# A change to a kernel

A Trainium2 kernel in raw Bass. Each change is traced through the code before it is run; then its result is given, and at the end why.

## The inputs

The reference program's inputs, by name, type and shape:

~~~text
x: float32 [16, 128, 128]
ctx_1024: float32 [16, 128, 128]
L0_xattn_igate_w: float32 [8, 384]
L0_xattn_igate_b: float32 [8]
L0_xattn_fgate_w: float32 [8, 384]
L0_xattn_fgate_b: float32 [8]
L0_xattn_ln_scale: float32 [128]
L0_ffn_k0: bool [256, 512]
L0_ffn_k1: bool [512, 512]
L0_ffn_k2: bool [512, 128]
L0_ffn_s0: float32 []
L0_ffn_s1: float32 []
L0_ffn_s2: float32 []
~~~

## The kernel

This version passes the check below. Parts that the changes do not touch are left out, as marked.

~~~python
from contextlib import ExitStack
import concourse.bass as bass
from concourse import mybir
F32 = mybir.dt.float32
F16 = mybir.dt.float16
BF16 = mybir.dt.bfloat16
U8 = mybir.dt.uint8
ALU = mybir.AluOpType
ACT = mybir.ActivationFunctionType
B, S, D = 16, 128, 128
NH = 8
DH = D // NH
GB = 4
# ... lines 14 to 25 stand in the diff
TOK = FG * S
XR = 3 * GB
# ... lines 28 to 34 stand in the diff
W0_SCALE = 2.0 ** -4
W1_SCALE = 2.0 ** -9
# ... lines 37 to 42 stand in the diff
    return tuple([(i, m) for i, m in part if 0 <= i < NF] for part in (early, late))
SUMS = [at for n in range(SLOTS) for part in ffn_of_slot(n) for at in part]
# ... lines 45 to 49 left out
def xattn_ffn(nc, x, ctx_in, igate_w, igate_b, fgate_w, fgate_b, ln_scale, k0, k1, k2, s0, s1, s2, running_max, out):
    with ExitStack() as stack:
        def sb(name, shape, dt=F32):
            return stack.enter_context(nc.sbuf_tensor(name, shape, dt))
        def ps(name, shape, dt=F32):
            return stack.enter_context(nc.psum_tensor(name, shape, dt))
        def sem(name):
            return stack.enter_context(nc.semaphore(name))
        ident = sb("ident", [128, 128])
        ident16 = sb("ident16", [128, 128], F16)
# ... lines 60 to 62 left out
        bias_in = sb("bias_in", [NH, 2])
# ... lines 64 to 71 stand in the diff
        k0_in = sb("k0_in", [128, 2, F], U8)
# ... lines 73 to 101 stand in the diff
        oT = sb("oT", [128, 2, 2, S])
# ... lines 103 to 114 left out
        x2T = sb("x2T", [128, 2, 2, TOK], F16)
# ... lines 116 to 125 stand in the diff
        x_loaded = [sem(f"x_loaded{g}") for g in range(NG)]
        gatew_loaded = sem("gatew_loaded")
        ffnw_loaded = sem("ffnw_loaded")
# ... lines 129 to 131 left out
        ident_ready = sem("ident_ready")
# ... lines 133 to 139 stand in the diff
        ffns_ready = sem("ffns_ready")
        w02_ready = sem("w02_ready")
        w1_ready = sem("w1_ready")
        q_stats = sem("q_stats")
        q_rstd = sem("q_rstd")
        xn_ready = sem("xn_ready")
        vals_ready = sem("vals_ready")
# ... lines 147 to 153 stand in the diff
        max_ready = sem("max_ready")
        m_ready = sem("m_ready")
        a_turned = sem("a_turned")
        a_ready = sem("a_ready")
        a_taken = sem("a_taken")
        am_turned = sem("am_turned")
# ... lines 160 to 169 stand in the diff
        oT_ready = sem("oT_ready")
        o_turned = sem("o_turned")
        o_read = sem("o_read")
# ... lines 173 to 191 left out
        def group_rows(dram, g):
# ... lines 193 to 206 stand in the diff
        def store(sp, f):
            sp.wait_ge(out_ready, f + 1)
# ... lines 209 to 212 left out
        def _(sp):
            def load_x(g):
                sp.dma_start(xs[:, GB * g:GB * (g + 1)], group_rows(x, g)).then_inc(x_loaded[g], 16)
            def load_ctx(g):
                sp.dma_start(cs_in[:, GB * g:GB * (g + 1)], group_rows(ctx_in, g)).then_inc(ctx_loaded[g], 16)
            for half in range(2):
                part = slice(2 * half, 2 * half + 2)
                sp.dma_start(xs[:, part], x[part].rearrange("b s d -> s b d")).then_inc(x0_loaded[half], 16)
            for n, bias in enumerate((igate_b, fgate_b)):
# ... lines 222 to 330 stand in the diff
                        h = 4 * half + i
                        last = pe.matmul(pO[32 * i:32 * i + VW, half], vals[:, n // GB % 2, n % GB, h],
                                         cmat[:, n % 2, h], start=True, stop=True)
                last.then_inc(pv_ready, 1)
            def turn_o(n):
                pe.wait_ge(oT_ready, n + 1)
                for half in range(2):
                    last = pe.transpose(pO[:, 2 + half], oT[:, n % 2, half], ident[:, :])
                last.then_inc(o_turned, 1)
# ... lines 340 to 346 stand in the diff
                pe.wait_ge(x2_low, n + 1)
                for part in range(2):
                    last = pe.transpose(x2_turns[:, f % 2, part, S * j:S * (j + 1)], x2p[:, n % 2, part], ident16[:, :])
# ... lines 350 to 355 stand in the diff
                        pe.wait_ge(out_ready, f_before + 1)
# ... lines 357 to 370 left out
                for u in range(FU):
# ... lines 372 to 380 left out
                    else:
                        pe.wait_ge(w1_ready, FT)
                        for k in range(FT):
                            if u == 0 and k % FU == 0:
                                pe.wait_ge(ffn_low, hidden_to(f, k // FU))
                            for part in range(2):
                                last = pe.matmul(bank[:, u], w1[:, k, columns], h1[:, k, part],
                                                 start=(k == 0 and part == 0), stop=(k == FT - 1 and part == 1))
# ... lines 389 to 395 stand in the diff
            for part in range(3):
                last = pe.transpose(pF[0][0:D, 0, 2 * NH * part:2 * NH * (part + 1)], gate_rows[:, D * part:D * (part + 1)],
                                    ident[0:2 * NH, 0:2 * NH])
# ... lines 399 to 459 stand in the diff
            def step(ins):
                own[0] += 1
                ins.then_inc(act_own, 1)
                act.wait_ge(act_own, own[0])
# ... lines 464 to 478 stand in the diff
                act.wait_ge(ffns_ready, 1)
                act.wait_ge(ffnw_loaded, 16 * 3)
# ... lines 481 to 515 stand in the diff
                               maxb[:, g % 2, j].rearrange("p h s -> p (h s)"), ACT.Exp, scale=-1.0).then_inc(exp_ready, 1)
            def take_o(n):
                act.wait_ge(pv_ready, n + 1)
                if n >= 2:
                    act.wait_ge(o_turned, n - 1)
                act.copy(oT[:, n % 2], pO[:, 0:2]).then_inc(oT_ready, 1)
# ... lines 522 to 533 left out
            def take_x2T(f):
                act.wait_ge(x2_turned, FG * (f + 1))
                if f >= 2:
                    act.wait_ge(ffn_sums, sums_to(f - 2, LAST // 2 - 1))
                act.copy(x2T[:, f % 2], x2_turns[:, f % 2]).then_inc(x2T_ready, 1)
            def high(f, m):
                if m == LAST:
                    return
                act.wait_ge(ffn_sums, sums_to(f, m))
                act.activation(hidden(f, m, 0), ffn_place(f, m), ACT.Relu).then_inc(ffn_high, 1)
            act.preload_act_table_set("natural_log_exp_and_others")
            act.dma_start(cs_in[:, 0:GB], group_rows(ctx_in, 0)).then_inc(ctx_loaded[0], 16)
            act.dma_start(gate_rows[0:NH, :], igate_w).then_inc(gatew_loaded, 16)
            act.dma_start(gate_rows[NH:2 * NH, :], fgate_w).then_inc(gatew_loaded, 16)
# ... lines 548 to 594 stand in the diff
            def mark(ins):
                own[0] += 1
                ins.then_inc(dve_own, 1)
                return own[0]
            def step(ins):
                dve.wait_ge(dve_own, mark(ins))
            def q_statistics(n):
                if n >= B:
                    return None
                if n < GB:
# ... lines 605 to 618 stand in the diff
                    after = q_statistics(n + 1) if n + 1 < first + count else None
                    q_moments(n, at)
                    at = after
            def norm_q(n):
                if n >= B:
# ... lines 624 to 633 stand in the diff
                    norm_q(n)
            def gate_scans(g):
                dve.wait_ge(f_ln_ready, g + 1)
                dve.wait_ge(f_neg_ready, g + 1)
                dve.wait_ge(gates_ready, 2 * g + 2)
                if g >= 1:
                    dve.wait_ge(m_ready, g)
                step(dve.tensor_tensor_scan(cumf[:, :], f_neg[:, :], f_ln[:, :], 0.0, ALU.add, ALU.add))
                if g >= 1:
                    dve.wait_ge(am_turned, g)
# ... lines 644 to 673 stand in the diff
            def normalizer_1(n):
# ... lines 675 to 681 stand in the diff
                return mark(dve.scalar_tensor_tensor(out=den[:, n % 2], in0=by_head(n)[:, :, ONE], scalar=EPS,
# ... lines 683 to 725 left out
            def low(f, m):
                if m == LAST:
# ... lines 728 to 730 left out
                    dve.scalar_tensor_tensor(out=outb[:, f % 2].rearrange("p j d -> p (j d)"), in0=ffn_place(f, m)[:, 0],
                                             scalar=s_work[:, 7:8],
                                             in1=x1[:, FG * f % XR:FG * f % XR + FG].rearrange("p j d -> p (j d)"),
                                             op0=ALU.mult, op1=ALU.add).then_inc(out_ready, 1)
                    return
# ... lines 736 to 744 stand in the diff
            q_span(0, 2)
# ... lines 746 to 753 left out
            norm_q(3)
# ... lines 755 to 773 stand in the diff
                behind_2 = 0 <= n - 2 < B
                for f, m in before:
                    low(f, m)
# ... lines 777 to 792 stand in the diff
                    at = normalizer_2(n - 1, at)
# ... lines 794 to 798 left out
                    x_moments(n - 2, x_at)
# ... lines 800 to 806 stand in the diff
                    low(f, m)
# ... lines 808 to 814 stand in the diff
            def step(ins):
                own[0] += 1
                ins.then_inc(pool_own, 1)
                pool.wait_ge(pool_own, own[0])
# ... lines 819 to 828 stand in the diff
            def take_values(n):
                if n >= B:
                    return
                g, j = divmod(n, GB)
                if j == 0:
                    pool.wait_ge(ctx_loaded[g], 16)
# ... lines 835 to 852 stand in the diff
                e = n % 2
# ... lines 854 to 875 left out
            def ffn_scalars():
# ... lines 877 to 882 left out
                step(pool.tensor_scalar(s_work[:, 6:7], s_work[:, 1:2], -W1_SCALE, None, ALU.mult))
# ... lines 884 to 908 stand in the diff
            pool.affine_select(out=never[:, :], in_=never[:, :], compare_op=ALU.is_ge, fill=NEVER, base=0,
                               pattern=[[1, S]], channel_multiplier=-1).then_inc(never_ready, 1)
# ... lines 911 to 932 stand in the diff
        'L0_xattn_ln_scale', 'L0_ffn_k0', 'L0_ffn_k1', 'L0_ffn_k2', 'L0_ffn_s0', 'L0_ffn_s1', 'L0_ffn_s2']
# ... lines 934 to 943 left out
    running_max = nc.dram_tensor("running_max", [NG, 128, S], F32, kind="Internal").ap()
# ... lines 945 to 948 left out
~~~

## The check

Each version is built for the chip and then run in the instruction-level simulator with its race detector on. The run must end, and the outputs must be finite and agree with the reference within bounds. A version can fail by a data race, a semaphore race, a deadlock, NaN or inf, wrong values, a read of memory that it has not written, or a refusal by the build. The simulator fills memory that was never written with NaN and refuses most reads of bytes that still belong to an earlier tile.

## Change 1, to the kernel above

~~~diff
--- before.py
+++ after.py
@@ -14,12 +14,12 @@
 NG = B // GB
 FG = 2
 NF = B // FG
-FFN_LAG = 5
+FFN_LAG = 4
 SLOTS = B + FFN_LAG + 2
 F = 512
 FT = F // 128
 FU = 2
-FB = 3
+FB = 2
 LAST = 2 * FT // FU
 VW = 32
 ONE = DH
@@ -28,7 +28,8 @@
 LN_EPS = 1e-5
 EPS = 1e-6
 LOWEST = -3.0e38
-DIRECT = GB
+DIRECT = 2
+LEAD = 3
 NEVER = 1e30
 QK_SCALE = 1.0 / DH ** 0.5
 X2_SCALE = 2.0 ** 12
@@ -37,6 +38,8 @@
 OUT_SCALE = 8.0 / (X2_SCALE * W0_SCALE * W1_SCALE)
 def spread_to(n):
     return sum(i >= DIRECT for i in range(n % (2 * GB), n + 1, 2 * GB))
+C_TURN, X_TURN = (2, 4, 6, 8), (3, 5, 7, 9)
+C_OUT, X_OUT = (2, 3, 5, 7), (2, 4, 6, 8)
 def ffn_of_slot(n):
     f, r = divmod(n - FFN_LAG, FG)
     early, late = (([(f - 1, 3)], [(f, 0), (f, 1)]), ([(f - 1, LAST)], [(f, 2)]))[r]
@@ -64,8 +67,8 @@
         gate_b = sb("gate_b", [128, 3])
         lns = sb("lns", [128, D])
         never = sb("never", [128, S], BF16)
-        head_parts = sb("head_parts", [128, 2, NH // 2])
-        head_rows = sb("head_rows", [128, NH // 2])
+        head_parts = sb("head_parts", [128, NH // 2])
+        head_rows = sb("head_rows", [128, 2])
         minus_half = sb("minus_half", [128, 2])
         s_in = sb("s_in", [128, 3])
         s_work = sb("s_work", [128, 8])
@@ -73,29 +76,29 @@
         k1_in = sb("k1_in", [128, FT, F], U8)
         k2_in = sb("k2_in", [128, FT, D], U8)
         w0 = sb("w0", [128, F], F16)
-        w0_less = sb("w0_less", [128, F], F16)
         w1 = sb("w1", [128, FT, F], F16)
         w2 = sb("w2", [128, FT, D], F16)
         xs = sb("xs", [128, B, D])
         cs_in = sb("cs_in", [128, B, D])
         vals = sb("vals", [128, 2, GB, NH, VW])
-        xn = sb("xn", [128, 2 * GB, D])
-        st_q = sb("st_q", [128, 2 * GB, 6])
-        mv_q = sb("mv_q", [128, 2 * GB, 2])
-        ve_q = sb("ve_q", [128, 2 * GB])
-        rs_q = sb("rs_q", [128, 2 * GB])
-        qcT = sb("qcT", [128, 2, GB, 2, S])
-        q_heads = sb("q_heads", [128, 2, GB, NH // 2, S])
+        xn = sb("xn", [128, B, D])
+        st_q = sb("st_q", [128, B, 6])
+        mv_q = sb("mv_q", [128, B, 2])
+        ve_q = sb("ve_q", [128, B])
+        rs_q = sb("rs_q", [128, B])
+        qcT = sb("qcT", [128, B, 2, S])
+        q_heads = sb("q_heads", [128, B, 2, S])
         f_neg = sb("f_neg", [128, S])
         f_abs = sb("f_abs", [128, S])
         f_exp = sb("f_exp", [128, S])
         f_ln = sb("f_ln", [128, S])
         cumf = sb("cumf", [128, S])
         a_row = sb("a_row", [128, S])
-        max_row = sb("max_row", [128, 2, S])
+        max_row = sb("max_row", [128, NG, S])
         m_row = sb("m_row", [128, S])
-        aT = sb("aT", [128, 2, GB, VW])
-        em = sb("em", [128, 2, GB, VW])
+        a_first = sb("a_first", [128, DIRECT, VW])
+        aT = sb("aT", [128, NG, GB, VW])
+        em = sb("em", [128, NG, GB, VW])
         maxb = sb("maxb", [128, 2, GB, NH, S])
         dmat = sb("dmat", [128, 2, NH, S])
         cmat = sb("cmat", [128, 2, NH, S])
@@ -116,10 +119,9 @@
         h1 = sb("h1", [128, FT, 2, TOK], F16)
         h2 = sb("h2", [128, FT, 2, TOK], F16)
         outb = sb("outb", [128, 2, FG, D])
-        pG = ps("pG", [128, 4, S])
-        pS = ps("pS", [128, NH, S])
+        pS = ps("pS", [128, NH // 2, 4 * S])
         pO = ps("pO", [128, 4, S])
-        pX = ps("pX", [128, NH // 2, S])
+        pX = ps("pX", [128, 4, S])
         pF = [ps(f"pF{i}", [128, 2, TOK], F32) for i in range(FB)]
         ctx_loaded = [sem(f"ctx_loaded{g}") for g in range(NG)]
         x0_loaded = [sem(f"x0_loaded{i}") for i in range(2)]
@@ -133,7 +135,6 @@
         never_ready = sem("never_ready")
         head_rows_ready = sem("head_rows_ready")
         consts_ready = sem("consts_ready")
-        q_heads_cleared = [sem(f"q_heads_cleared{p}") for p in range(2)]
         cleared = sem("cleared")
         gatew_turned = sem("gatew_turned")
         gatew_ready = sem("gatew_ready")
@@ -147,7 +148,7 @@
         turned = sem("turned")
         turned_out = sem("turned_out")
         q0_out = sem("q0_out")
-        q0_spread = sem("q0_spread")
+        heads_ready = sem("heads_ready")
         gates_ready = sem("gates_ready")
         f_neg_ready = sem("f_neg_ready")
         f_ln_ready = sem("f_ln_ready")
@@ -160,10 +161,10 @@
         am_ready = sem("am_ready")
         max_stored = sem("max_stored")
         max_spread = [[sem(f"max_spread{p}{j}") for j in range(GB)] for p in range(2)]
-        heads_spread = [sem(f"heads_spread{p}") for p in range(2)]
         scores_ready = sem("scores_ready")
         exp_ready = sem("exp_ready")
         direct_spread = sem("direct_spread")
+        direct_read = sem("direct_read")
         placed = sem("placed")
         c_ready = sem("c_ready")
         pv_ready = sem("pv_ready")
@@ -193,14 +194,19 @@
             return dram[GB * g:GB * (g + 1)].rearrange("b s d -> s b d")
         def ffn_place(f, m):
             return pF[SUMS.index((f, m)) % FB][:, :]
-        def direct_place(i, half):
-            if i % 2 == 1 and half == 1:
-                return pX[:, :]
-            bank = pF[2 if i % 2 else half]
-            return bank[:, :].rearrange("p a (h s) -> p (a h) s", s=S)
+        def pf_rows(bank):
+            return pF[bank][:, :].rearrange("p a (h s) -> p (a h) s", s=S)
+        def direct_place(half):
+            return pf_rows(half)
+        def scores_place(r):
+            return pS[:, r, 0:2 * S]
+        def ctx_place(g):
+            return pS[:, (0, 3)[g]].rearrange("p (j s) -> p j s", s=S) if g < 2 else pf_rows(0)
+        def gate_place(g, n):
+            return pS[:, 1 + n, 0:S] if g == 0 else pX[:, n] if g == 1 else pf_rows(1)[:, n]
+        def am_place(g, n):
+            return pX[:, n] if g == 0 else pX[:, 2 + n] if g == 1 else pf_rows(1)[:, 2 + n]
         x2_turns = pX[:, :].rearrange("p h s -> p (h s)").bitcast(F16).rearrange("p (f r t) -> p f r t", f=2, r=2)
-        def gate_place(g, n):
-            return pX[:, 0] if g == 0 and n == 0 else pG[:, n]
         def hidden(f, m, part):
             tile = FU * m % FT
             return (h1 if m < LAST // 2 else h2)[:, tile:tile + FU, part]
@@ -222,109 +228,94 @@
                 sp.dma_start(bias_in[:, n:n + 1], bias.rearrange("(h a) -> h a", a=1)).then_inc(gatew_loaded, 16)
             load_x(1)
             load_ctx(1)
+            load_x(2)
+            load_ctx(2)
+            load_x(3)
+            load_ctx(3)
             for k_dram, k_in in ((k0, k0_in), (k1, k1_in), (k2, k2_in)):
                 sp.dma_start(k_in[:, :, :], k_dram.rearrange("(c p) n -> p c n", p=128)).then_inc(ffnw_loaded, 16)
-            def spread_heads(g):
-                sp.wait_ge(q_heads_cleared[g % 2], 1)
-                if g == 0:
-                    sp.wait_ge(turned_out, 1)
-                    sp.wait_ge(q0_out, 1)
-                else:
-                    sp.wait_ge(turned_out, 2 * (g + 1))
-                if g >= 2:
-                    sp.wait_ge(scores_ready, GB * (g - 1))
-                first = 1 if g == 0 else 0
-                for h in range(NH):
-                    sp.dma_start(q_heads[DH * h:DH * (h + 1), g % 2, first:, h % 4],
-                                 qcT[DH * h:DH * (h + 1), g % 2, first:, 0]).then_inc(heads_spread[g % 2], 16)
-            def store_max(g):
+            for g in range(NG):
                 sp.wait_ge(max_ready, g + 1)
-                sp.dma_start(running_max[g], max_row[:, g % 2, :]).then_inc(max_stored, 16)
-            spread_heads(0)
-            load_x(2)
-            load_x(3)
-            load_ctx(2)
-            load_ctx(3)
-            for g in range(1, NG):
-                spread_heads(g)
-                store_max(g)
+                sp.dma_start(running_max[g], max_row[:, g]).then_inc(max_stored, 16)
             for f in range(NF):
                 store(sp, f)
             for p in range(2):
                 sp.wait_ge(out_stored[p], 16 * (NF // 2))
         @block.tensor
         def _(pe):
-            def turn_ctx(g, place):
+            def turn_ctx(g):
+                pe.wait_ge(ctx_loaded[g], 16)
+                if g == 2:
+                    pe.wait_ge(direct_read, 2 * DIRECT)
+                if g == 3:
+                    pe.wait_ge(turned_out, X_OUT[2])
                 for j in range(GB):
-                    last = pe.transpose(place[:, j], cs_in[:, GB * g + j], ident[:, :])
+                    last = pe.transpose(ctx_place(g)[:, j], cs_in[:, GB * g + j], ident[:, :])
                 last.then_inc(turned, 1)
             def turn_xn(first, count, place):
+                pe.wait_ge(xn_ready, first + count)
                 for j in range(count):
-                    last = pe.transpose(place[:, j], xn[:, (first + j) % (2 * GB)], ident[:, :])
+                    last = pe.transpose(place[:, j], xn[:, first + j], ident[:, :])
                 last.then_inc(turned, 1)
-            def turn_late_ctx(g):
-                pe.wait_ge(ctx_loaded[g], 16)
-                pe.wait_ge(am_ready, g)
-                turn_ctx(g, pG)
             def turn_late_xn(g):
-                pe.wait_ge(xn_ready, GB * (g + 1))
-                pe.wait_ge(turned_out, 2 * g + 1)
-                turn_xn(GB * g, GB, pG)
+                if g == 1:
+                    pe.wait_ge(am_ready, 1)
+                else:
+                    pe.wait_ge(turned_out, C_OUT[g])
+                turn_xn(GB * g, GB, pX if g == 1 else pf_rows(0))
             def gates(g):
                 if g == 0:
                     pe.wait_ge(gatew_ready, 1)
                     pe.wait_ge(q0_out, 1)
-                    pe.wait_ge(turned_out, 2)
-                else:
-                    pe.wait_ge(turned_out, 2 * (g + 1))
-                if g == 1:
-                    pe.wait_ge(am_ready, 1)
+                pe.wait_ge(turned_out, X_OUT[g])
+                if g == 2:
+                    pe.wait_ge(direct_read, 2 * DIRECT)
+                if g == 3:
+                    pe.wait_ge(am_ready, 3)
                 for n in (1, 0):
                     for part, w in ((1, wkv), (0, wq)):
                         for j in range(GB):
-                            last = pe.matmul(gate_place(g, n)[32 * j:32 * j + VW], w[:, n, :], qcT[:, g % 2, j, part],
+                            last = pe.matmul(gate_place(g, n)[32 * j:32 * j + VW], w[:, n, :], qcT[:, GB * g + j, part],
                                              start=(part == 1), stop=(part == 0))
                     last.then_inc(gates_ready, 1)
             def turn_am(g):
                 pe.wait_ge(m_ready, g + 1)
-                pe.transpose(pG[:, 2], a_row[:, :], ident[:, :])
-                pe.transpose(pG[:, 3], m_row[:, :], ident[:, :]).then_inc(am_turned, 1)
-            def spread_never(i):
-                if i >= 2:
-                    pe.wait_ge(exp_ready, i - 1)
+                pe.transpose(am_place(g, 0), a_row[:, :], ident[:, :])
+                pe.transpose(am_place(g, 1), m_row[:, :], ident[:, :]).then_inc(am_turned, 1)
+            def spread_max(i, half):
+                if i == 0:
+                    pe.wait_ge(never_ready, 1)
                 else:
-                    pe.wait_ge(never_ready, 1)
-                for half in range(2):
-                    pe.matmul(direct_place(i, half), ident16[:, :], never[:, :].unsqueeze(1).broadcast_to([128, 4, S]),
-                              start=True, stop=False)
-            def spread_max(i, half):
+                    pe.wait_ge(direct_read, 2 * (i - 1) + half + 1)
+                pe.matmul(direct_place(half), ident16[:, :], never[:, :].unsqueeze(1).broadcast_to([128, 4, S]),
+                          start=True, stop=False)
                 if i == 0:
                     pe.wait_ge(max_ready, 1)
                 for h in range(4 * half, 4 * half + 4):
                     row = 32 * i + h
-                    last = pe.matmul(direct_place(i, half)[:, h % 4], ident[:, row:row + 1].broadcast_to([128, 128]),
+                    last = pe.matmul(direct_place(half)[:, h % 4], ident[:, row:row + 1].broadcast_to([128, 128]),
                                      max_row[:, 0], start=False, stop=(h % 4 == 3))
                 last.then_inc(direct_spread, 1)
             def scores(n):
-                g, j = divmod(n, GB)
+                g = n // GB
                 if n == 0:
-                    pe.wait_ge(q0_spread, 1)
-                    pe.wait_ge(turned_out, 3)
-                elif n == 1 or j == 0:
-                    pe.wait_ge(heads_spread[g % 2], 16 * NH * (g // 2 + 1))
-                if n >= 1:
+                    pe.wait_ge(turned_out, C_OUT[1])
+                    pe.wait_ge(a_ready, 1)
+                else:
                     pe.wait_ge(c_ready, 2 * n)
-                for half in range(2):
-                    rows = slice(64 * half, 64 * (half + 1))
-                    last = pe.matmul(pS[:, 4 * half:4 * half + 4].rearrange("p h s -> p (h s)"), qcT[rows, g % 2, j, 1],
-                                     q_heads[rows, g % 2, j].rearrange("p h s -> p (h s)"), start=True, stop=True)
+                if n % GB == 0:
+                    pe.wait_ge(heads_ready, g + 1)
+                for r in range(NH // 2):
+                    rows = slice(32 * r, 32 * (r + 1))
+                    last = pe.matmul(scores_place(r), qcT[rows, n, 1], q_heads[rows, n].rearrange("p e s -> p (e s)"),
+                                     start=True, stop=True)
                 last.then_inc(scores_ready, 1)
             def weigh(n):
                 pe.wait_ge(vals_ready, n + 1)
                 if n >= 1:
                     pe.wait_ge(o_read, n)
                 else:
-                    pe.wait_ge(turned_out, 4)
+                    pe.wait_ge(turned_out, 1)
                 for half in range(2):
                     pe.wait_ge(c_ready, 2 * n + (half + 1 if n == 0 else 2))
                     for i in range(4):
@@ -340,7 +331,7 @@
             def turn_x2(n):
                 f, j = divmod(n, FG)
                 if n == 0:
-                    pe.wait_ge(exp_ready, DIRECT)
+                    pe.wait_ge(am_ready, 2)
                 if j == 0 and f >= 1:
                     pe.wait_ge(x2T_ready, f)
                 pe.wait_ge(x2_high, n + 1)
@@ -350,6 +341,10 @@
                 last.then_inc(x2_turned, 1)
             def ffn(f, m):
                 at = SUMS.index((f, m))
+                if at == 0:
+                    pe.wait_ge(turned_out, X_OUT[3])
+                if at == 1:
+                    pe.wait_ge(am_ready, 4)
                 if at >= FB:
                     f_before, m_before = SUMS[at - FB]
                     if m_before == LAST:
@@ -389,7 +384,7 @@
                 last.then_inc(ffn_sums, 1)
             def keep_busy(products):
                 for _ in range(products):
-                    pe.matmul(pF[FB - 1][:, 0, 0:128], ident[:, :], ident[:, :], start=True, stop=True)
+                    pe.matmul(pF[1][:, 0, 0:128], ident[:, :], ident[:, :], start=True, stop=True)
             pe.wait_ge(ident_ready, 1)
             keep_busy(8)
             pe.wait_ge(gatew_loaded, 16 * 4)
@@ -399,61 +394,53 @@
             for j in range(GB):
                 last = pe.matmul(pF[0][32 * j:32 * j + VW, 0, 6 * NH:6 * NH + 2], ident[0:NH, 0:VW], bias_in[:, :], start=True, stop=True)
             last.then_inc(gatew_turned, 1)
-            pe.wait_ge(xn_ready, 2)
             turn_xn(0, 2, pO)
-            pe.wait_ge(ctx_loaded[0], 16)
-            turn_ctx(0, pG)
-            pe.wait_ge(xn_ready, GB)
+            turn_ctx(0)
             turn_xn(2, 2, pX)
             keep_busy(2)
             gates(0)
-            spread_never(0)
-            pe.wait_ge(ctx_loaded[1], 16)
-            turn_ctx(1, pS)
+            turn_ctx(1)
             keep_busy(4)
             pe.wait_ge(a_ready, 1)
-            pe.transpose(pG[:, 2], a_row[:, :], ident[:, :]).then_inc(a_turned, 1)
+            pe.transpose(am_place(0, 0), a_row[:, :], ident[:, :]).then_inc(a_turned, 1)
             spread_max(0, 0)
             spread_max(0, 1)
             pe.wait_ge(m_ready, 1)
             pe.wait_ge(a_taken, 1)
-            pe.transpose(pG[:, 3], m_row[:, :], ident[:, :]).then_inc(am_turned, 1)
+            pe.transpose(am_place(0, 1), m_row[:, :], ident[:, :]).then_inc(am_turned, 1)
             scores(0)
-            spread_never(1)
             spread_max(1, 0)
             spread_max(1, 1)
-            pe.wait_ge(xn_ready, 2 * GB)
-            pe.wait_ge(turned_out, 1)
-            turn_xn(GB, GB, pO)
+            turn_late_xn(1)
             gates(1)
             for n in range(SLOTS):
-                g, k = divmod(n, GB)
-                prepare = n < B and g + 1 < NG
                 early, late = ffn_of_slot(n)
-                if prepare and k == 0 and n > 0:
-                    gates(g + 1)
                 if 0 < n < B:
                     scores(n)
-                if prepare and (k == 1 and g > 0 or n == 2):
-                    turn_am(g + 1)
-                if k == 3 and g + 2 < NG:
-                    turn_late_ctx(g + 2)
+                if n == 1:
+                    turn_ctx(2)
+                    turn_am(1)
+                if n == 2:
+                    gates(2)
+                if n == 3:
+                    turn_am(2)
+                    gates(3)
+                if n == 4:
+                    turn_am(3)
                 if 0 <= n - 1 < B:
                     weigh(n - 1)
-                if 0 <= n - 4 < B:
-                    turn_x2(n - 4)
-                if k == 3 and g + 2 < NG:
-                    turn_late_xn(g + 2)
+                if 0 <= n - 3 < B:
+                    turn_x2(n - 3)
+                if n == 2:
+                    turn_ctx(3)
                 for f, m in early:
                     ffn(f, m)
                 if 0 <= n - 1 < B:
                     turn_o(n - 1)
+                if n in (1, 2):
+                    turn_late_xn(n + 1)
                 for f, m in late:
                     ffn(f, m)
-                if n + 2 < DIRECT:
-                    spread_never(n + 2)
-                    spread_max(n + 2, 0)
-                    spread_max(n + 2, 1)
         @block.scalar
         def _(act):
             own = [0]
@@ -464,15 +451,16 @@
             def turn_out(at, out, place):
                 act.wait_ge(turned, at)
                 act.copy(out, place).then_inc(turned_out, 1)
-            def turn_out_late(g):
-                act.wait_ge(scores_ready, GB * (g - 1))
-                turn_out(2 * g + 2, qcT[:, g % 2, :, 1], pG[:, :])
+            def ctx_out(g):
+                turn_out(C_TURN[g], qcT[:, GB * g:GB * (g + 1), 1], ctx_place(g))
+            def xn_out(g):
+                turn_out(X_TURN[g], qcT[:, GB * g:GB * (g + 1), 0], pX[:, :] if g == 1 else pf_rows(0))
             def gate_logs(g):
                 act.wait_ge(gates_ready, 1 if g == 0 else 2 * (g + 1))
                 if g >= 1:
                     act.wait_ge(max_ready, g)
-                act.activation(f_neg[:, :], pG[:, 1], ACT.Relu, bias=gate_b[:, 2:3], scale=-1.0).then_inc(f_neg_ready, 1)
-                step(act.activation(f_abs[:, :], pG[:, 1], ACT.Abs, bias=gate_b[:, 1:2]))
+                act.activation(f_neg[:, :], gate_place(g, 1), ACT.Relu, bias=gate_b[:, 2:3], scale=-1.0).then_inc(f_neg_ready, 1)
+                step(act.activation(f_abs[:, :], gate_place(g, 1), ACT.Abs, bias=gate_b[:, 1:2]))
                 step(act.activation(f_exp[:, :], f_abs[:, :], ACT.Exp, scale=-1.0))
                 act.activation(f_ln[:, :], f_exp[:, :], ACT.Ln, bias=1.0).then_inc(f_ln_ready, 1)
             def ffn_weights_1(k):
@@ -481,35 +469,24 @@
                 act.activation(w1[:, k], k1_in[:, k], ACT.Identity, bias=s_work[:, 6:7],
                                scale=s_work[:, 5:6]).then_inc(w1_ready, 1)
             def take_m(g):
-                e = em[:, g % 2].rearrange("p j h -> p (j h)")
-                step(act.activation(e, pG[:, 3], ACT.Exp, scale=-1.0))
+                e = em[:, g].rearrange("p j h -> p (j h)")
+                step(act.activation(e, am_place(g, 1), ACT.Exp, scale=-1.0))
                 act.activation(e, e, ACT.Copy, bias=EPS).then_inc(am_ready, 1)
             def gate_out(g):
                 act.wait_ge(am_turned, g + 1)
-                if g >= 2:
-                    act.wait_ge(o_read, GB * (g - 1))
-                    act.wait_ge(placed, GB * (g - 2))
-                else:
-                    act.wait_ge(exp_ready, 2)
-                act.activation(aT[:, g % 2].rearrange("p j h -> p (j h)"), pG[:, 2], ACT.Copy, scale=-1.0)
+                act.activation(aT[:, g].rearrange("p j h -> p (j h)"), am_place(g, 0), ACT.Copy,
+                               scale=-1.0).then_inc(a_taken, 1)
                 take_m(g)
             def decay_direct(n, half):
-                if half == 0 and n >= 2:
-                    act.wait_ge(c_ready, 2 * (n - 1))
                 act.wait_ge(direct_spread, 2 * n + half + 1)
                 for h in range(4 * half, 4 * half + 4):
-                    last = act.activation(dmat[:, n % 2, h], direct_place(n, half)[:, h % 4], ACT.Exp,
-                                          bias=aT[:, 0, n, h:h + 1], scale=-1.0)
-                if half == 1:
-                    last.then_inc(exp_ready, 1)
+                    last = act.activation(dmat[:, n % 2, h], direct_place(half)[:, h % 4], ACT.Exp,
+                                          bias=a_first[:, n, h:h + 1], scale=-1.0)
+                last.then_inc(direct_read, 1)
             def decay(n):
-                if n >= B:
+                if not DIRECT <= n < B:
                     return
                 g, j = divmod(n, GB)
-                if n < DIRECT:
-                    decay_direct(n, 0)
-                    decay_direct(n, 1)
-                    return
                 act.wait_ge(max_spread[g % 2][j], 16 * spread_to(n))
                 act.wait_ge(c_ready, 2 * (n - 1))
                 act.activation(dmat[:, n % 2].rearrange("p h s -> p (h s)"),
@@ -548,47 +525,54 @@
             act.dma_start(lns[:, :], ln_scale.rearrange("(a d) -> a d", a=1).broadcast_to([128, D])).then_inc(lns_loaded, 16)
             for i, s in enumerate((s0, s1, s2)):
                 act.dma_start(s_in[:, i:i + 1], s.rearrange("(a d) -> a d", a=1).broadcast_to([128, 1])).then_inc(ffns_loaded, 16)
-            turn_out(1, qcT[:, 0, 0:2, 0], pO[:, 0:2])
-            turn_out(2, qcT[:, 0, :, 1], pG[:, :])
+            turn_out(1, qcT[:, 0:2, 0], pO[:, 0:2])
+            ctx_out(0)
             act.wait_ge(gatew_ready, 1)
             gate_logs(0)
-            turn_out(4, qcT[:, 1, :, 1], pS[:, 0:GB])
+            ctx_out(1)
             act.wait_ge(a_turned, 1)
-            act.copy(aT[:, 0].rearrange("p j h -> p (j h)"), pG[:, 2]).then_inc(a_taken, 1)
-            act.wait_ge(a_taken, 1)
-            decay(0)
+            step(act.copy(a_first[:, :].rearrange("p j h -> p (j h)"), am_place(0, 0)[:, 0:DIRECT * VW]))
+            act.activation(aT[:, 0].rearrange("p j h -> p (j h)"), am_place(0, 0), ACT.Copy, scale=-1.0).then_inc(a_taken, 1)
+            decay_direct(0, 0)
+            decay_direct(0, 1)
             act.wait_ge(am_turned, 1)
             take_m(0)
-            turn_out(5, qcT[:, 1, :, 0], pO[:, :])
             for n in range(SLOTS):
-                g, k = divmod(n, GB)
-                prepare = n < B and g + 1 < NG
                 early, late = ffn_of_slot(n)
                 for f, m in ffn_of_slot(n - 1)[1]:
-                    high(f, m)
-                if prepare and k == 0 and n > 0:
-                    gate_logs(g + 1)
-                if prepare and k == 1 and g > 0:
-                    gate_out(g + 1)
-                if 0 <= n - 1 < B:
-                    take_o(n - 1)
-                if k == 3 and g + 2 < NG:
-                    turn_out_late(g + 2)
-                    turn_out(2 * g + 7, qcT[:, g % 2, :, 0], pG[:, :])
-                if n == 2:
-                    gate_out(1)
-                if (n - FFN_LAG) % FG == 0 and 0 <= n - FFN_LAG < B:
-                    take_x2T((n - FFN_LAG) // FG)
-                decay(n + 1)
-                for f, m in early:
                     high(f, m)
                 if 0 <= n - 3 < B:
                     norm_x(n - 3)
                     x2_take_high(n - 3)
                 if n == 0:
+                    decay_direct(1, 0)
+                    xn_out(1)
+                    decay_direct(1, 1)
                     gate_logs(1)
-                if n < FT:
-                    ffn_weights_1(n)
+                if n == 1:
+                    ctx_out(2)
+                if n == 2:
+                    gate_logs(2)
+                if n == 3:
+                    gate_out(2)
+                    gate_logs(3)
+                if n == 4:
+                    gate_out(3)
+                if 0 <= n - 1 < B:
+                    take_o(n - 1)
+                if n == 1:
+                    gate_out(1)
+                if n == 2:
+                    ctx_out(3)
+                decay(n + 1)
+                if (n - FFN_LAG) % FG == 0 and 0 <= n - FFN_LAG < B:
+                    take_x2T((n - FFN_LAG) // FG)
+                if n in (1, 2):
+                    xn_out(n + 1)
+                for f, m in early:
+                    high(f, m)
+                if 1 <= n <= FT:
+                    ffn_weights_1(n - 1)
         @block.vector
         def _(dve):
             own = [0]
@@ -605,14 +589,12 @@
                     dve.wait_ge(x0_loaded[n // 2], 16)
                 elif n % GB == 0:
                     dve.wait_ge(x_loaded[n // GB], 16)
-                return mark(dve.bn_stats(st_q[:, n % (2 * GB)], xs[:, n]))
+                return mark(dve.bn_stats(st_q[:, n], xs[:, n]))
             def q_moments(n, stats):
                 if n >= B:
                     return
                 dve.wait_ge(dve_own, stats)
-                if n >= 2 * GB:
-                    dve.wait_ge(q_rstd, n - 2 * GB + 1)
-                dve.bn_aggr(mv_q[:, n % (2 * GB)], st_q[:, n % (2 * GB)]).then_inc(q_stats, 1)
+                dve.bn_aggr(mv_q[:, n], st_q[:, n]).then_inc(q_stats, 1)
             def q_span(first, count):
                 at = q_statistics(first)
                 for n in range(first, first + count):
@@ -624,10 +606,7 @@
                     return
                 dve.wait_ge(q_rstd, n + 1)
                 dve.wait_ge(q_stats, n + 1)
-                if n >= 2 * GB and n % GB == 0:
-                    dve.wait_ge(turned, 3 if n // GB == 2 else 5)
-                e = n % (2 * GB)
-                dve.tensor_scalar(xn[:, e], xs[:, n], mv_q[:, e, 0:1], rs_q[:, e:e + 1],
+                dve.tensor_scalar(xn[:, n], xs[:, n], mv_q[:, n, 0:1], rs_q[:, n:n + 1],
                                   ALU.subtract, ALU.mult).then_inc(xn_ready, 1)
             def norm_group(g):
                 for n in range(GB * g, GB * (g + 1)):
@@ -644,30 +623,21 @@
                 dve.scalar_tensor_tensor(out=a_row[:, :], in0=gate_place(g, 0), scalar=gate_b[:, 0:1], in1=cumf[:, :],
                                          op0=ALU.add, op1=ALU.add).then_inc(a_ready, 1)
                 dve.wait_ge(a_ready, g + 1)
-                if g == 2:
-                    dve.wait_ge(direct_spread, 2 * DIRECT)
-                if g == 3:
-                    dve.wait_ge(max_stored, 16)
-                dve.tensor_tensor_scan(max_row[:, g % 2], a_row[:, :], a_row[:, :], LOWEST,
+                dve.tensor_tensor_scan(max_row[:, g], a_row[:, :], a_row[:, :], LOWEST,
                                        ALU.max, ALU.max).then_inc(max_ready, 1)
                 dve.wait_ge(max_ready, g + 1)
-                dve.tensor_tensor(m_row[:, :], max_row[:, g % 2], cumf[:, :], ALU.subtract).then_inc(m_ready, 1)
+                dve.tensor_tensor(m_row[:, :], max_row[:, g], cumf[:, :], ALU.subtract).then_inc(m_ready, 1)
             def make_c(n):
-                dve.wait_ge(exp_ready, n + 1)
+                if n < DIRECT:
+                    dve.wait_ge(direct_read, 2 * (n + 1))
+                else:
+                    dve.wait_ge(exp_ready, n - DIRECT + 1)
                 if n >= 2:
                     dve.wait_ge(pv_ready, n - 1)
                 dve.wait_ge(scores_ready, n + 1)
-                if n == 0:
-                    for half in range(2):
-                        part = slice(4 * half, 4 * half + 4)
-                        dve.scalar_tensor_tensor(out=cmat[:, 0, part].rearrange("p h s -> p (h s)"),
-                                                 in0=pS[:, part].rearrange("p h s -> p (h s)"), scalar=QK_SCALE,
-                                                 in1=dmat[:, 0, part].rearrange("p h s -> p (h s)"),
-                                                 op0=ALU.mult, op1=ALU.mult).then_inc(c_ready, 1)
-                    return
-                dve.scalar_tensor_tensor(out=cmat[:, n % 2].rearrange("p h s -> p (h s)"),
-                                         in0=pS[:, :].rearrange("p h s -> p (h s)"), scalar=QK_SCALE,
-                                         in1=dmat[:, n % 2].rearrange("p h s -> p (h s)"),
+                dve.scalar_tensor_tensor(out=cmat[:, n % 2].rearrange("p (r e) s -> p r (e s)", e=2),
+                                         in0=pS[:, :, 0:2 * S], scalar=QK_SCALE,
+                                         in1=dmat[:, n % 2].rearrange("p (r e) s -> p r (e s)", e=2),
                                          op0=ALU.mult, op1=ALU.mult).then_inc(c_ready, 2)
             def by_head(n):
                 return pO[:, 2:4].rearrange("p a (i v) -> p (a i) v", v=VW)
@@ -675,7 +645,7 @@
                 dve.wait_ge(o_turned, n + 1)
                 dve.wait_ge(am_ready, n // GB + 1)
                 return mark(dve.scalar_tensor_tensor(out=den[:, n % 2], in0=by_head(n)[:, :, ONE], scalar=EPS,
-                                                     in1=em[:, n // GB % 2, n % GB, 0:NH],
+                                                     in1=em[:, n // GB, n % GB, 0:NH],
                                                      op0=ALU.subtract, op1=ALU.max, reverse0=True))
             def normalizer_2(n, before):
                 dve.wait_ge(dve_own, before)
@@ -736,9 +706,14 @@
                 dve.wait_ge(ffn_high, hidden_to(f, m))
                 dve.scalar_tensor_tensor(out=hidden(f, m, 1), in0=ffn_place(f, m), scalar=0.0, in1=hidden(f, m, 0),
                                          op0=ALU.max, op1=ALU.subtract).then_inc(ffn_low, 1)
+            def ffn_weights_0_2():
+                dve.wait_ge(ffns_ready, 1)
+                dve.wait_ge(ffnw_loaded, 16 * 3)
+                step(dve.tensor_tensor(w0[:, :], k0_in[:, 0], k0_in[:, 1], ALU.subtract))
+                dve.tensor_scalar(w0[:, :], w0[:, :], s_work[:, 4:5], None, ALU.mult)
+                dve.tensor_scalar(w2[:, :, :], k2_in[:, :, :], 2.0, 1.0, ALU.mult, ALU.subtract).then_inc(w02_ready, 1)
             def gate_cols(part):
                 return pF[0][0:D, 0, 2 * NH * part:2 * NH * (part + 1)].rearrange("p (n h) -> p n h", n=2)
-            dve.memset(q_heads[:, 0], 0.0).then_inc(q_heads_cleared[0], 1)
             step(dve.memset(wq[:, :, :], 0.0))
             dve.memset(wkv[:, :, :], 0.0).then_inc(cleared, 1)
             dve.wait_ge(cleared, 1)
@@ -755,19 +730,17 @@
             step(dve.tensor_scalar(gate_b[:, 2:3], gate_b[:, 1:2], -1.0, None, ALU.mult))
             dve.tensor_tensor(wkv[:, :, 0:NH], gate_cols(2), wkv[:, :, 0:NH], ALU.add).then_inc(gatew_ready, 1)
             dve.wait_ge(turned, 3)
-            dve.tensor_copy(qcT[:, 0, 2:4, 0], pX[:, 0:2]).then_inc(q0_out, 1)
+            dve.tensor_copy(qcT[:, 2:4, 0], pX[:, 0:2]).then_inc(q0_out, 1)
             dve.wait_ge(head_rows_ready, 1)
             dve.wait_ge(turned_out, 1)
-            dve.wait_ge(q_heads_cleared[0], 1)
-            dve.tensor_tensor(q_heads[:, 0, 0], qcT[:, 0, 0, 0].unsqueeze(1).broadcast_to([128, 4, S]),
-                              head_rows[:, :].unsqueeze(2).broadcast_to([128, 4, S]), ALU.mult).then_inc(q0_spread, 1)
-            q_span(GB, 2)
+            dve.wait_ge(q0_out, 1)
+            dve.tensor_scalar(q_heads[:, 0:GB, 0], qcT[:, 0:GB, 0], head_rows[:, 0:1], None, ALU.mult)
+            dve.tensor_scalar(q_heads[:, 0:GB, 1], qcT[:, 0:GB, 0], head_rows[:, 1:2], None, ALU.mult).then_inc(heads_ready, 1)
+            q_span(GB, GB)
             gate_scans(0)
-            q_span(GB + 2, 2)
             norm_group(1)
+            q_span(2 * GB, GB)
             for n in range(SLOTS):
-                g, k = divmod(n, GB)
-                prepare = n < B and g + 1 < NG
                 before = ffn_of_slot(n - 1)[1]
                 early, late = ffn_of_slot(n)
                 behind = 0 <= n - 1 < B
@@ -777,16 +750,12 @@
                 if n < B:
                     make_c(n)
                 if n == 0:
-                    q_span(2 * GB, GB)
-                if n == 1:
-                    gate_scans(1)
-                if prepare and k == 0 and n > 0:
-                    gate_scans(g + 1)
-                q_at = q_statistics(n + 3 * GB)
+                    q_span(3 * GB, GB)
+                    norm_group(2)
+                if 1 <= n < NG:
+                    gate_scans(n)
                 if behind:
                     at = normalizer_1(n - 1)
-                if n >= 2:
-                    norm_q(n + 3 * GB - 2)
                 if behind_2:
                     residual(n - 2)
                 if behind:
@@ -800,7 +769,6 @@
                 if behind:
                     head_out(n - 1, at)
                     at = h_statistics(n - 1)
-                q_moments(n + 3 * GB, q_at)
                 if behind:
                     h_moments(n - 1, at)
                 for f, m in early:
@@ -808,7 +776,9 @@
                 if behind:
                     h_centred(n - 1)
                 if n == 1:
-                    norm_group(2)
+                    norm_group(3)
+                if n == 2:
+                    ffn_weights_0_2()
         @block.gpsimd
         def _(pool):
             own = [0]
@@ -819,10 +789,8 @@
             def q_scale(n, count=1):
                 if n >= B:
                     return
-                e = n % (2 * GB)
+                e = n
                 pool.wait_ge(q_stats, n + count)
-                if n >= 2 * GB:
-                    pool.wait_ge(xn_ready, n + count - 2 * GB)
                 step(pool.tensor_scalar(ve_q[:, e:e + count], mv_q[:, e:e + count, 1], LN_EPS, None, ALU.add))
                 pool.tensor_tensor(rs_q[:, e:e + count], ve_q[:, e:e + count],
                                    minus_half[:, 0:1].broadcast_to([128, count]), ALU.pow).then_inc(q_rstd, count)
@@ -835,18 +803,24 @@
                 if n >= 2 * GB:
                     pool.wait_ge(pv_ready, n - 2 * GB + 1)
                 pool.tensor_copy(vals[:, g % 2, j, :, 0:DH], cs_in[:, n].rearrange("p (h d) -> p h d", d=DH)).then_inc(vals_ready, 1)
+            def heads(g):
+                part = slice(GB * g, GB * (g + 1))
+                pool.wait_ge(turned_out, X_OUT[g])
+                for e in range(2):
+                    last = pool.tensor_scalar(q_heads[:, part, e], qcT[:, part, 0], head_rows[:, e:e + 1], None, ALU.mult)
+                last.then_inc(heads_ready, 1)
             def place(n):
                 if not DIRECT <= n < B:
                     return
                 g, j = divmod(n, GB)
-                pool.wait_ge(am_ready, g + 1)
-                if n >= 3 * GB:
-                    pool.wait_ge(exp_ready, n - 2 * GB + 1)
-                pool.affine_select(out=maxb[:, g % 2, j], in_=aT[:, g % 2, j, 0:NH].unsqueeze(2).broadcast_to([128, NH, S]),
+                pool.wait_ge(a_taken, g + 1)
+                if n >= 2 * GB + DIRECT:
+                    pool.wait_ge(exp_ready, n - 2 * GB - DIRECT + 1)
+                pool.affine_select(out=maxb[:, g % 2, j], in_=aT[:, g, j, 0:NH].unsqueeze(2).broadcast_to([128, NH, S]),
                                    compare_op=ALU.is_ge, fill=NEVER, base=0, pattern=[[0, NH], [1, S]],
                                    channel_multiplier=-1).then_inc(placed, 1)
                 pool.wait_ge(placed, n - DIRECT + 1)
-                pool.wait_ge(max_stored, 16 * g)
+                pool.wait_ge(max_stored, 16 * (g + 1))
                 pool.dma_start(maxb[:, g % 2, j], running_max[g:g + 1, 32 * j:32 * j + NH].broadcast_to([128, NH, S]),
                                accum_op=ALU.add).then_inc(max_spread[g % 2][j], 16)
             def hx_scale(n):
@@ -884,25 +858,20 @@
                 step(pool.tensor_tensor(s_work[:, 7:8], s_work[:, 2:3], s_work[:, 3:4], ALU.mult))
                 step(pool.tensor_tensor(s_work[:, 7:8], s_work[:, 7:8], s_in[:, 2:3], ALU.mult))
                 pool.tensor_scalar(s_work[:, 7:8], s_work[:, 7:8], OUT_SCALE, None, ALU.mult).then_inc(ffns_ready, 1)
-            def ffn_weights_0_2():
-                pool.wait_ge(ffns_ready, 1)
-                pool.wait_ge(ffnw_loaded, 16 * 3)
-                pool.tensor_scalar(w0[:, :], k0_in[:, 0], s_work[:, 4:5], None, ALU.mult)
-                step(pool.tensor_scalar(w0_less[:, :], k0_in[:, 1], s_work[:, 4:5], None, ALU.mult))
-                step(pool.tensor_tensor(w0[:, :], w0[:, :], w0_less[:, :], ALU.subtract))
-                pool.tensor_scalar(w2[:, :, :], k2_in[:, :, :], 2.0, 1.0, ALU.mult, ALU.subtract).then_inc(w02_ready, 1)
             step(pool.memset(minus_half[:, :], -0.5))
             step(pool.memset(ident[:, :], 0.0))
             pool.affine_select(out=ident[:, :], in_=ident[:, :], compare_op=ALU.not_equal, fill=1.0, base=0,
                                pattern=[[-1, 128]], channel_multiplier=1).then_inc(ident_ready, 1)
             pool.wait_ge(ident_ready, 1)
             step(pool.tensor_copy(ident16[:, :], ident[:, :]))
-            step(pool.memset(head_parts[:, :, :], 1.0))
-            step(pool.affine_select(out=head_parts[:, :, :], in_=head_parts[:, :, :], compare_op=ALU.is_ge, fill=0.0,
-                                    base=0, pattern=[[-64, 2], [-DH, 4]], channel_multiplier=1))
-            step(pool.affine_select(out=head_parts[:, :, :], in_=head_parts[:, :, :], compare_op=ALU.is_ge, fill=0.0,
-                                    base=DH - 1, pattern=[[64, 2], [DH, 4]], channel_multiplier=-1))
-            pool.tensor_tensor(head_rows[:, :], head_parts[:, 0], head_parts[:, 1], ALU.add).then_inc(head_rows_ready, 1)
+            step(pool.memset(head_parts[:, :], 1.0))
+            step(pool.affine_select(out=head_parts[:, :], in_=head_parts[:, :], compare_op=ALU.is_ge, fill=0.0,
+                                    base=0, pattern=[[-2 * DH, 4]], channel_multiplier=1))
+            step(pool.affine_select(out=head_parts[:, :], in_=head_parts[:, :], compare_op=ALU.is_ge, fill=0.0,
+                                    base=DH - 1, pattern=[[2 * DH, 4]], channel_multiplier=-1))
+            step(pool.tensor_tensor(head_parts[:, 0:2], head_parts[:, 0:2], head_parts[:, 2:4], ALU.add))
+            step(pool.tensor_tensor(head_rows[:, 0:1], head_parts[:, 0:1], head_parts[:, 1:2], ALU.add))
+            pool.tensor_scalar(head_rows[:, 1:2], head_rows[:, 0:1], -1.0, 1.0, ALU.mult, ALU.add).then_inc(head_rows_ready, 1)
             q_scale(0, 2)
             q_scale(2, 2)
             step(pool.memset(never[:, :], 0.0))
@@ -911,22 +880,27 @@
             step(pool.memset(vals[:, :, :, :, DH:VW], 0.0))
             pool.memset(vals[:, :, :, :, ONE:ONE + 1], 1.0).then_inc(consts_ready, 1)
             pool.wait_ge(consts_ready, 1)
-            pool.memset(q_heads[:, 1], 0.0).then_inc(q_heads_cleared[1], 1)
             take_values(0)
             pool.wait_ge(lns_loaded, 16)
             pool.tensor_scalar(lns[:, :], lns[:, :], 1.0 / X2_SCALE, None, ALU.mult).then_inc(lns_ready, 1)
             q_scale(GB, GB)
+            take_values(1)
+            take_values(2)
+            for n in range(DIRECT, LEAD):
+                place(n)
+            q_scale(2 * GB, GB)
+            place(LEAD)
+            take_values(3)
+            q_scale(3 * GB, GB)
             ffn_scalars()
-            for n in range(1, GB):
-                take_values(n)
-            q_scale(2 * GB, GB)
-            ffn_weights_0_2()
             for n in range(SLOTS):
-                place(n + 2)
-                take_values(n + GB)
                 if 0 <= n - 3 < B:
                     x2_take_low(n - 3)
-                q_scale(n + 3 * GB)
+                if n > 0:
+                    place(n + LEAD)
+                take_values(n + GB)
+                if 1 <= n < NG:
+                    heads(n)
                 if 0 <= n - 1 < B + 1:
                     hx_scale(n)
 _INS = ['x', 'ctx_1024', 'L0_xattn_igate_w', 'L0_xattn_igate_b', 'L0_xattn_fgate_w', 'L0_xattn_fgate_b',
~~~

### Trace

1. Hunks in order.
- Constants: FFN_LAG 5→4, FB 3→2, DIRECT 4→2, new LEAD, C_TURN, X_TURN, C_OUT, X_OUT.
- SBUF: `xn`, `st_q`..`rs_q`, `qcT`, `q_heads` get B entries; `max_row`, `aT`, `em` get NG; `a_first` is new; `w0_less` goes.
- PSUM: `pG` goes; `pS` becomes four banks; `pX` and `pO` are one each; `pF` is two.
- Semaphores: `heads_ready` and `direct_read` are new; `heads_spread`, `q0_spread` and `q_heads_cleared` go.
- SP: the head-spread DMAs go; four `running_max` stores run in a plain loop.
- PE: new places, row-tiled scores, all gate groups done by slot 3.
- ACT: `ctx_out`, `xn_out`, `a_taken` in `gate_out`, halves of `decay_direct`, and a new slot order.
- DVE: no ring waits; `max_row[:, g]`; one-piece `make_c`; `ffn_weights_0_2`; `gate_scans(n)` in slots 1 to 3.
- Pool: `heads`, earlier `place`, and `max_stored` waits of 16*(g+1).

2. Space. PSUM is 4+1+1+2 = 8 banks. SBUF growth is mainly `qcT` +8 KiB, `xn` +4 KiB, and 1 KiB each for `aT`, `em` and `max_row`. Some declarations are left out, so no total is formed; the printed buffers come to about 150 KiB, against roughly 208 usable.

3. Do the turn counts agree? PE increments `turned` for xn(0,2), ctx0, xn(2,2), ctx1, xn1, ctx2, xn2, ctx3, xn3, giving 1..9. C_TURN (2,4,6,8) and X_TURN (3,5,7,9) match. ACT increments `turned_out` for xn0's half, ctx0, ctx1, xn1, ctx2, xn2, ctx3, xn3, giving 1..8, so C_OUT (2,3,5,7) and X_OUT (2,4,6,8) match.

4. Banks of the prologue. ctx0 is in pS bank 0, gates(0) in banks 2 and 1, ctx1 in bank 3. `scores(0)` overwrites all four, behind `pe.wait_ge(turned_out, C_OUT[1])` (ACT has read banks 0, 2 and 3) and `pe.wait_ge(a_ready, 1)` (DVE has read bank 1). The score matmuls use row tiles 0, 32, 64, 96, each with its own bank; the Trainium skill's PSUM page forbids different row tiles meeting in one bank at once. `scores_place(r)` closes it.

5. pX. xn(2,2) is read before `q0_out`, and gates(0) waits for that. a_row goes to pX[:,0]; m_row follows `a_taken` 1. xn1 waits `am_ready` 1, gates(1) waits `turned_out` 4, and turn_am(1) waits `m_ready` 2, behind `f_ln_ready` 2 and the DVE read. The first x2 turn waits `am_ready` 2. No two engines meet there.

6. pF. `spread_max(1, half)` waits `direct_read` 1 and 2; ctx2 and gates(2) wait 4. In bank 0, xn2, ctx3, xn3 and ffn at 0 wait `turned_out` 5, 6, 7 and 8. In bank 1, turn_am(2) waits `m_ready` 3, gates(3) `am_ready` 3, turn_am(3) `m_ready` 4, and ffn at 1 `am_ready` 4. Each earlier reader is closed.

7. Does FB = 2 deadlock? SUMS begins (0,0),(0,1),(0,2),(0,3),(1,0),(1,1),(0,4),(1,2). In slot 6, (1,1) needs bank 1 back from (0,3). DVE's low(0,3) sits in slot 6 after work that needs turn_o(5), which PE issues before (1,1). Slot 7's (0,4) needs low(1,0), first in DVE's slot 7. The last pair, (7,3) and (7,4), falls in slots 20 and 21, and SLOTS is 22. No cycle shows; the exact waits after line 355 are partly left out.

8. Heads. `head_parts` gives ones at p-32a in 0..15; summed, column 0 is the even heads, and 1-x gives the odd ones. DVE writes group 0 after `turned_out` 1 and `q0_out`. Head 2r+e matches `"p (r e) s -> p r (e s)"`. Pool's first `heads_ready` increment follows `turned_out` 4, and xn1 is turned by PE after scores(0), so it cannot meet the wait of 1.

9. Decay. `a_first` holds +a as the exponent's bias; `aT` holds -a for `place`, under `a_taken` g+1. For n=2 `spread_to` gives 1, for n=8 it gives 1, and for n=10 it gives 2. `maxb` reuse at n=10 waits `exp_ready` 1, which is decay(2). The values agree. `w0` is `k0_in[:, 0]` less `k0_in[:, 1]`, stepped, then scaled, so it is also sound.

10. Now the stores: `for g in range(NG): sp.wait_ge(max_ready, g + 1)` then a DMA with `.then_inc(max_stored, 16)`. There is one semaphore, and SP never waits for one store before issuing the next. Can two stores be in flight while a wait for the earlier is pending? Pool waits `pool.wait_ge(max_stored, 16 * (g + 1))`.

Store 0: place(2) waits for 16. Store 1 needs `max_ready` 2 from gate_scans(1) in DVE slot 1. Slot 0's norm_group(2) needs `q_rstd` 12, from q_scale(8,4), which Pool issues after place(2). So store 1 is ordered behind that wait.

Store 1: place(4), Pool slot 1, waits for 32. Store 2 needs `max_ready` 3 from gate_scans(2) in DVE slot 2. Its waits are `f_ln_ready` 3, `gates_ready` 6, `m_ready` 2 and `am_turned` 2; the make_c(2) before it needs decay(2), hence place(2) only. norm_group(3) needs q_scale(12,4), also before place(4). No printed line links place(4) to it; the body of `h_centred` is left out.

11. Store 2 against store 3 needs no unseen line. Store 3 follows gate_scans(3) in DVE slot 3. The wait of 48 is first made by place(8), Pool slot 5. To reach it Pool passes hx_scale(4), after DVE's later work, and DVE slot 3 cannot depend on Pool slot 5. At most `max_ready` separates the two stores, and that says nothing about store 2 landing.

So store 3's increments may count towards 48 while store 2 has engines unfinished. The DMA page of the Trainium skill warns of exactly this: two DMAs in flight on one semaphore let the wait pass early, and completion on an issuing engine is not FIFO.

12. Was this closed before? The old place(4) sat on the path to decay(4), make_c(4) and gate_scans(2) in slot 4, so store 2 was issued only after the wait for store 1. gate_scans(3) in slot 8 likewise followed place(8). Moving the scans to slots 1 to 3 removes that chain, and nothing replaces it. The other in-flight loads each have a semaphore of their own (`ctx_loaded[g]`, `max_spread[p][j]`).

13. Weighing. Turn counts, banks, ffn order and heads all close. The remaining fault is that `max_stored` at 48, and likely at 32, can be met by increments of different stores. It holds in the order graph whatever the timing; in real time the stores lie a slot apart, so values would likely be right. The detector should report a semaphore race first; a data race on `running_max` is the second reading. Residual doubt is whether it treats DMAs of one queue as ordered.

Verdict before the run: it fails with a semaphore race (chance of passing: 27 in 100).

### Result

The version failed with a semaphore race.

~~~text
SemaphoreRace: SP (I-70) increments semaphore 143:max_stored from 32 to 48 and is not ordered after Pool (I-2462)'s wait for it >= 32, which can be met by SP (I-68) (incremented it to 32) and also by this update: on hardware the wait may pass after either.
~~~

## Trying a fix

Step 10 found it: SP (I-68) is store 1, I-70 is store 2, and Pool (I-2462)'s wait for 32 on `max_stored` is likely place(4)'s. Step 11's wait for 48 has the same slip. Each store needs its own count; four semaphores supply it without holding SP.

~~~diff
--- before.py
+++ after.py
@@ -160,5 +160,5 @@
         am_turned = sem("am_turned")
         am_ready = sem("am_ready")
-        max_stored = sem("max_stored")
+        max_stored = [sem(f"max_stored{g}") for g in range(NG)]
         max_spread = [[sem(f"max_spread{p}{j}") for j in range(GB)] for p in range(2)]
         scores_ready = sem("scores_ready")
@@ -237,5 +237,5 @@
             for g in range(NG):
                 sp.wait_ge(max_ready, g + 1)
-                sp.dma_start(running_max[g], max_row[:, g]).then_inc(max_stored, 16)
+                sp.dma_start(running_max[g], max_row[:, g]).then_inc(max_stored[g], 16)
             for f in range(NF):
                 store(sp, f)
@@ -821,5 +821,5 @@
                                    channel_multiplier=-1).then_inc(placed, 1)
                 pool.wait_ge(placed, n - DIRECT + 1)
-                pool.wait_ge(max_stored, 16 * (g + 1))
+                pool.wait_ge(max_stored[g], 16)
                 pool.dma_start(maxb[:, g % 2, j], running_max[g:g + 1, 32 * j:32 * j + NH].broadcast_to([128, NH, S]),
                                accum_op=ALU.add).then_inc(max_spread[g % 2][j], 16)
~~~

Each `max_stored[g]` is raised by one store only, so a wait for 16 means that row group g of `running_max` has landed, and place(n) reads only that group. The patch adds three semaphores, while the change dropped five and added two, so the total returns to the old one. No new wait enters, so no cycle can come from it. The main risk is a second fault in the reordered slots or in left-out lines, hidden by this first report. Chance of passing: 77 in 100.

The patched version passed the check.

The run confirms that the unordered increments are gone and the reordered slots pass, though not on a chip. The patch cures the fault: place(n) waits for the one store it reads, and no overlap is given up. The declaration, the store's increment and Pool's wait depend on one another and were run together. The guess that I-2462 is place(4)'s wait rests on the code, not on the message. The other store pairs were never named separately.

## Why change 1 failed

The rule that decides the case comes from the message and the DMA page of the Trainium skill: when two DMAs share a semaphore, the increments of the one that a wait does not count must be ordered after that wait, or after the increments that it counts. Two DMAs in flight at once give neither order.

Before change 1, gate_scans(2) came in slot 4, after make_c(4), which needed decay(4) and so place(4)'s wait. The change moved it to slot 2 and removed that protection; gate_scans(1) already stood in slot 1.

By that page a chip could read stale `running_max` if both stores overlap.

The trace in hindsight. Step 10 found the reported pair, store 2 against the wait for 32, but left it open because `h_centred` is left out; step 11 turned to store 3 against 48. The result settles the 32 pair as unordered; the 48 pair is not named in the message and remains a code argument.

The last sentence of step 12 is false: "The other in-flight loads each have a semaphore of their own". `ffnw_loaded` is shared by three loads and `gatew_loaded` by four; they are safe because the waits ask for the totals, `16 * 3` and `16 * 4`. `ffns_loaded` is also shared by three loads, and its wait is left out.

Step 10's list of the waits of gate_scans(2) omits `f_neg_ready` 3. ACT raises it before `f_ln_ready` 3, so the argument stands.

Step 13's "values would likely be right" and step 11's place of hx_scale rest on guesses or left-out lines. Step 7's bank waits are partly unseen; the patched version passed with them unchanged. The doubt over DMAs of one queue is settled: the checker did not take these two stores' increments as ordered.

To carry over. When a change moves a DMA or its producer, look at each completion semaphore that it shares with other DMAs. For every wait for less than the total, the increments that the wait does not count must be ordered after the wait, or after the increments that it counts. Where neither order holds, give each DMA a semaphore of its own or add the order.
